# A change to a kernel

A Trainium2 kernel in raw Bass. Each change is traced through the code before it is run; then its result is given, and at the end why.

## The inputs

From the reference program:

~~~python
kernel_name = 'mk_gnn_ffn_d4_gnn_r16_3dbe13'
~~~

The reference program's inputs, by name, type and shape:

~~~text
x: float32 [3125, 256]
src: int32 [50000]
dst: int32 [50000]
edge_attr_3: float32 [50000, 3]
L0_gnn_W0: float32 [256, 256]
L0_gnn_b0: float32 [256]
L0_gnn_g0: float32 [256]
L0_gnn_beta0: float32 [256]
L0_gnn_W1: float32 [256, 256]
L0_gnn_b1: float32 [256]
L0_gnn_g1: float32 [256]
L0_gnn_beta1: float32 [256]
L0_ffn_gate_w: float32 [256, 8]
L0_ffn_gate_b: float32 [8]
L0_ffn_w1: float32 [8, 256, 1024]
L0_ffn_b1: float32 [8, 1024]
L0_ffn_w2: float32 [8, 1024, 256]
L0_ffn_b2: float32 [8, 256]
L1_gnn_W1: float32 [256, 512]
L1_gnn_b1: float32 [512]
L1_gnn_g1: float32 [512]
L1_gnn_be1: float32 [512]
L1_gnn_W2: float32 [512, 512]
L1_gnn_b2: float32 [512]
L1_gnn_g2: float32 [512]
L1_gnn_be2: float32 [512]
L1_gnn_W3: float32 [512, 256]
L1_gnn_b3: float32 [256]
L1_ffn_Wg: float32 [256, 8]
L1_ffn_bg: float32 [8]
L1_ffn_bias: float32 [8]
L1_ffn_W1: float32 [8, 256, 512]
L1_ffn_b1: float32 [8, 512]
L1_ffn_W2: float32 [8, 512, 256]
L1_ffn_b2: float32 [8, 256]
L2_gnn_W: float32 [256, 256]
L2_gnn_a_src: float32 [8, 32]
L2_gnn_a_dst: float32 [8, 32]
L2_gnn_edge_W: float32 [256, 3]
L2_gnn_edge_b: float32 [256]
L2_gnn_bias: float32 [256]
L2_ffn_Wr: float32 [256, 8]
L2_ffn_br: float32 [8]
L2_ffn_W1: float32 [8, 256, 256]
L2_ffn_b1: float32 [8, 256]
L2_ffn_g1: float32 [8, 256]
L2_ffn_be1: float32 [8, 256]
L2_ffn_m1: float32 [8, 256]
L2_ffn_v1: float32 [8, 256]
L2_ffn_W2: float32 [8, 256, 256]
L2_ffn_b2: float32 [8, 256]
L2_ffn_g2: float32 [8, 256]
L2_ffn_be2: float32 [8, 256]
L2_ffn_m2: float32 [8, 256]
L2_ffn_v2: float32 [8, 256]
L2_ffn_Wo: float32 [8, 256, 256]
L2_ffn_bo: float32 [8, 256]
L3_gnn_W: float32 [256, 256]
L3_gnn_att_src: float32 [4, 64]
L3_gnn_att_dst: float32 [4, 64]
L3_gnn_bias: float32 [256]
L3_ffn_Wg: float32 [256, 8]
L3_ffn_bg: float32 [8]
L3_ffn_W1: float32 [8, 256, 512]
L3_ffn_b1: float32 [8, 512]
L3_ffn_W2: float32 [8, 512, 256]
L3_ffn_b2: float32 [8, 256]
~~~

## The kernel

This version passes the check below. Parts that the changes do not touch are left out, as marked.

~~~python
import numpy as np
import concourse.bass as bass
from concourse import mybir
F32, I32, BF16 = mybir.dt.float32, mybir.dt.int32, mybir.dt.bfloat16
F16 = mybir.dt.float16
ALU, ACT, AX = mybir.AluOpType, mybir.ActivationFunctionType, mybir.AxisListType
ds = bass.ds
P = 128
NODES, D = 3125, 256
B = 125
NBLK = NODES // B
EDGES = 50000
SC = -(-EDGES // P)
EXP = 8
URS = {0: 512, 1: 256, 3: 256}
UNITS = {0: EXP, 1: (2 * NODES + EXP * (URS[1] - 1)) // URS[1], 3: (2 * NODES + EXP * (URS[3] - 1)) // URS[3]}
STEPS = {l: -(-NODES // URS[l]) for l in URS}
SPARE = max(UNITS[l] * URS[l] for l in URS)
CLEAR = 4 * P
AWAY = SPARE + NODES
assert SPARE % CLEAR == 0
CAP = 489
TU = 5
# ... lines 24 to 30 stand in the diff
PIECES = ((0, 408), (408, 406), (814, 406), (1220, 405))
# ... lines 32 to 37 stand in the diff
PF = 8
RT = 16
NBANK = 8
BW = RT + RT // NBANK
BIG = float(2.0 ** 100)
XW = NBLK * D
# ... lines 44 to 46 left out
C_ID, C_IOTA, C_STRICT, C_UPTO, C_ONE, C_TILE, C_EPS = 0, 128, 256, 381, 506, 634, 634 + NT1
# ... lines 48 to 75 left out
        self.eng, self.sem, self.n, self.i, self.per, self.k = eng, sem, 0, None, 0, 0
# ... lines 77 to 91 left out
def hold(eng, sem, value):
    eng.wait_ge(sem, value)
    eng.nop(nofuse=True)
# ... lines 95 to 100 left out
    def sb(self, name, shape, dtype):
        return self.nc.alloc_sbuf_tensor(self.name(name), shape, dtype)
    def psum(self, name):
        return self.nc.alloc_psum_tensor(self.name(name), [P, 512], F32)
    def sem(self, name):
        return self.nc.alloc_semaphore(self.name(name))
def build(nc, a, out, upto=99):
    m = Mem(nc)
    sb = m.sb
    m.X = sb("x_res", [B, XW], F32)
    m.bufa = sb("bufa", [P, BUFW], F32)
    m.bufb = sb("bufb", [P, BUFW], F32)
    m.cst = sb("cst", [P, C_END], F32)
# ... lines 114 to 117 left out
    m.dinv_row = m.scratch[:, 0:NODES]
# ... lines 119 to 121 left out
    m.build_tab = sb("build_tab", [1, NT1 // 16 * BTW], I32)
    m.build_ends = sb("build_ends", [1, 64], I32)
    m.fresh = sb("fresh", [P, NT], F32)
    m.slots = sb("slots", [P, NT1], I32)
    m.seg = sb("seg", [P, 128], F32)
    m.bounds = sb("bounds", [1, 64], I32)
    m.small = sb("small", [P, 1400], F32)
# ... lines 129 to 136 stand in the diff
    m.passed = nc.dram_tensor("passed", (NT // EG, P, EG * D), F32, kind="Internal").ap()
    m.tokens = nc.dram_tensor("tokens", (AWAY + 2 * NBLK * P, D), F32, kind="Internal").ap()
    m.answers = nc.dram_tensor("answers", (SPARE, D), F32, kind="Internal").ap()
    m.units = sb("units", [1, UNITS[1]], I32)
    m.ldram = nc.dram_tensor("edges", (P * NT1 + SC, PF), F32, kind="Internal").ap()
    m.lsorted = nc.dram_tensor("edges_sorted", (P * (NT + NT1), PF), F32, kind="Internal").ap()
# ... lines 143 to 147 left out
    m.moved = 0
    m.block_regs = {}
    X, XN = m.X, m.bufb[:B, 0:XW]
    H, other = m.bufa[:B, 0:XW], m.bufa[:B, XW:2 * XW]
    aggT = lambda q: m.bufb[:, XW + q * NODES:XW + (q + 1) * NODES]
    rows_of = lambda k: XN[:, k * D:(k + 1) * D]
    ring = Ring([m.bufa[:, i * KS * CC:(i + 1) * KS * CC].rearrange("p (k w) -> p k w", k=KS) for i in range(3)])
    r = Ranks(m)
    rank_tables(nc, m, r)
    for l in range(2):
        with nc.cleanup_on_exit():
            rest = m.bufa[:, 3 * KS * CC:]
# ... lines 160 to 192 left out
def load(nc, m):
    with nc.cleanup_on_exit():
        loaded = m.sem("loaded")
        with nc.Block() as block:
            @block.sync
# ... lines 198 to 211 stand in the diff
            pool.wait_ge(moved, 16 * tiles)
    return also
def split_nodes(v, link, x, block, low, t, whole):
    link(v.tensor_scalar(t, x, 1.0 / B, None, ALU.mult))
    link(v.tensor_copy(whole, t))
# ... lines 217 to 228 left out
def bin_edges(nc, m):
    C = SC
    with nc.cleanup_on_exit():
        sb, sem = m.sb, m.sem
        names = ["key", "sid", "hi", "lo", "shi", "slo", "far", "weight", "onehot", "scan", "tmp", "rank", "zero",
                 "slot", "pair"]
        W = {n: m.bufa[:, i * C:(i + 1) * C] for i, n in enumerate(names)}
# ... lines 236 to 245 left out
        cnt, tot, tiles, tstart, base, ti, none = (bt[:, 64 * i:64 * i + NBIN] for i in range(7))
# ... lines 247 to 258 left out
        XN = m.bufb[:B, 0:XW]
        ps, pd, pq = m.psum("ps"), m.psum("pd"), m.psum("pq")
        iota = m.cst[:, C_IOTA:C_IOTA + NBLK]
        edges_in, attr_in, rest_in, filled, steps = (
            sem(n) for n in ("edges_in", "attr_in", "rest_in", "filled", "steps"))
        counted, prefixed, prefilled, blank, blanked = (
            sem(n) for n in ("counted", "prefixed", "prefilled", "blank", "blanked"))
        hot, hot_used, sent, listed, slotted, packed = (
            sem(n) for n in ("hot", "hot_used", "sent", "listed", "slotted", "packed"))
# ... lines 268 to 271 left out
        with nc.Block() as block:
            @block.sync
            def _(sp):
                sp.dma_start(keyi, m.a["by_dst"]).then_inc(edges_in, 16)
                sp.dma_start(sidi, m.a["by_src"]).then_inc(edges_in, 16)
# ... lines 277 to 285 left out
                sp.wait_ge(blank, 1)
# ... lines 287 to 306 left out
            def _(pe):
                pe.wait_ge(counted, 1)
                pe.matmul(ps[:, 0:NBIN], m.cst[:, C_BELOW:C_BELOW + P], cnt, start=True, stop=True)
                pe.matmul(ps[:, 64:64 + NBIN], m.cst[:, C_ONE:C_ONE + P], cnt, start=True,
                          stop=True).then_inc(prefixed, 1)
                for i, (lo, hi, c, n) in enumerate(hots):
                    tgt = pd if lo == "slo" else pq
                    pe.wait_ge(hot, i + 1)
                    for q in range(n):
                        mm = pe.matmul(tgt[:B, 0:NBLK], hotl[:, i % 4 * 4 + q, :], hoth[:, i % 4 * 4 + q, :],
                                       start=(c + q == 0), stop=(c + q == C - 1))
                    mm.then_inc(hot_used, 1)
            @block.scalar
            def _(act):
# ... lines 321 to 323 left out
                act.activation(m.dinv, pq[:B, 0:NBLK], ACT.Sqrt, bias=m.cst[:B, C_ONE:C_ONE + 1]).then_inc(rooted, 1)
            @block.vector
            def _(v):
                link = Chain(v, steps).link
                fv = fill.rearrange("p (c f) -> p c f", f=PF)
                link(v.memset(fill, 0.0))
                link(v.memset(fv[:, :, 6:7], -BIG))
                v.memset(fv[:, :, 1:2], -1.0).then_inc(filled, 1)
                v.memset(zeros, 0.0).then_inc(blank, 1)
                v.memset(W["rank"], 0.0)
# ... lines 334 to 339 stand in the diff
                link(v.tensor_copy(W["key"], keyi))
                split_nodes(v, link, W["key"], W["hi"], W["lo"], W["tmp"], iq)
                link(v.tensor_scalar(W["far"], W["sid"], float(GSRC), None, ALU.is_ge))
                link(v.tensor_scalar(W["weight"], W["far"], 511.0, 1.0, ALU.mult, ALU.add))
                for b in range(NBLK):
                    link(v.scalar_tensor_tensor(W["onehot"], W["hi"], float(b), W["weight"], ALU.is_equal, ALU.mult))
                    link(v.tensor_tensor_scan(W["scan"], W["onehot"], W["zero"], 0.0, ALU.add, ALU.add))
                    v.tensor_copy(packed_cnt[:, b:b + 1], W["scan"][:, C - 1:C])
                    link(v.scalar_tensor_tensor(W["tmp"], W["hi"], float(b), W["scan"], ALU.is_equal, ALU.mult))
# ... lines 349 to 354 left out
                v.tensor_copy(pairs[:, :, 1], ci9).then_inc(counted, 1)
# ... lines 356 to 375 left out
                    link(v.tensor_tensor(W["slot"], W["slot"], W["tmp"], ALU.add))
                link(v.tensor_tensor(W["slot"], W["slot"], W["rank"], ALU.add))
                link(v.tensor_copy(iq, W["slot"]))
# ... lines 379 to 382 left out
                link(v.scalar_tensor_tensor(W["slot"], W["tmp"], float(NT1), W["scan"], ALU.mult, ALU.add))
                link(v.tensor_scalar(W["tmp"], m.cst[:, C_TILE:C_TILE + C], float(P * NT1), None, ALU.add))
                link(v.scalar_tensor_tensor(W["tmp"], W["hi"], float(NBLK), W["tmp"], ALU.is_ge, ALU.mult))
                link(v.tensor_tensor(W["slot"], W["slot"], W["tmp"], ALU.add))
                v.tensor_copy(m.slots[:, 0:C], W["slot"]).then_inc(slotted, 1)
                v.tensor_copy(payv[:, :, 0].bitcast(I32), sidi).then_inc(packed, 1)
                v.tensor_copy(payv[:, :, 1], W["lo"]).then_inc(packed, 1)
# ... lines 390 to 468 left out
                for i, (lo, hi, c, n) in enumerate(hots):
# ... lines 470 to 472 left out
                    v.tensor_tensor(hotl[:, at0:at0 + n, :],
                                    m.cst[:, C_IOTA:C_IOTA + B].unsqueeze(1).broadcast_to([P, n, B]),
                                    W[lo][:, c:c + n].unsqueeze(2).broadcast_to([P, n, B]), ALU.is_equal)
                    v.tensor_tensor(hoth[:, at0:at0 + n, :], iota.unsqueeze(1).broadcast_to([P, n, NBLK]),
                                    W[hi][:, c:c + n].unsqueeze(2).broadcast_to([P, n, NBLK]),
                                    ALU.is_equal).then_inc(hot, 1)
                v.wait_ge(hot_used, len(hots))
                link(v.tensor_scalar(m.degmax, pd[:B, 0:NBLK], 1.0, None, ALU.max))
                v.reciprocal(m.rdeg, m.degmax)
                v.tensor_scalar(m.own, m.degmax, -1.0, 1.0, ALU.mult, ALU.add)
                v.wait_ge(rooted, 1)
                v.tensor_copy(m.deg, pq[:B, 0:NBLK])
                v.reciprocal(m.dinv, m.dinv)
def build_adjacency(nc, m):
    lst = fields(m)
    NR, NS = 6, 4
    with nc.cleanup_on_exit():
        sem = m.sem
        space = Arena(m.bufa)
# ... lines 492 to 502 stand in the diff
        with nc.Block() as block:
            @block.vector
            def _(v):
                for j in range(13):
                    o = v.tensor_scalar(count[:, j * B:(j + 1) * B + (j == 12)], m.cst[:, C_IOTA:C_IOTA + B + (j == 12)],
                                        float(j * B), None, ALU.add)
                o.then_inc(counted, 1)
                v.wait_ge(counted, 1)
                for t in range(NT1):
                    if t % 4 == 0:
                        if t >= 8:
                            v.wait_ge(summed, t - 4)
                        v.tensor_tensor(hot[:, t % 8:t % 8 + 4, :],
                                        m.cst[:, C_IOTA:C_IOTA + P].unsqueeze(1).broadcast_to([P, 4, P]),
                                        lst[:, t:t + 4, 1].unsqueeze(2).broadcast_to([P, 4, P]),
                                        ALU.is_equal).then_inc(hot_ready, 1)
                    if t >= NR:
                        v.wait_ge(summed, t - NR + 1)
                    v.tensor_scalar(wide[:, t % NR, :], count[:, :], lst[:, t, 7:8], None,
                                    ALU.is_equal).then_inc(wide_ready, 1)
            @block.tensor
            def _(pe):
                regs = [pe.alloc_register(f"build{q}") for q in range(16)]
                for t in range(NT1):
                    if t % 16 == 0:
                        pe.load(regs, m.build_tab[0:1, t // 16 * BTW:t // 16 * BTW + 16])
                        at = [pe.snap(r, min_val=0, max_val=2048) for r in regs]
# ... lines 530 to 537 stand in the diff
                                       start=False, stop=False, skip_group_check=True)
                    mm.then_inc(summed, 1)
# ... lines 540 to 548 stand in the diff
                    if k >= NS:
                        act.wait_ge(stored[k % NS], k // NS * 16)
                    hold(act, summed, act.value_load(m.build_ends[0:1, k:k + 1], min_val=1, max_val=NT1))
                    for j, (c, w) in enumerate(PIECES):
                        o = act.activation(stage[:, k % NS, c:c + w], piece(k, j), ACT.Copy)
                    o.then_inc(taken, 1)
                    if k + 2 < NBIN:
                        act.wait_ge(taken, k + 1)
# ... lines 557 to 583 stand in the diff
def layernorm(nc, m, src, dst, also=None):
    with nc.cleanup_on_exit():
        sem = m.sem
        st = m.small[:B, 0:6 * NBLK]
        f = st.rearrange("p (t s) -> p s t", s=6)
        mean, var, dif, std, inv, nb = [m.small[:B, 200 + 32 * i:200 + 32 * i + NBLK] for i in range(6)]
        steps, var_ready, std_ready = sem("steps"), sem("var_ready"), sem("std_ready")
        with nc.Block() as block:
            if also:
                also(block)
            @block.vector
            def _(v):
                c = Chain(v, steps)
# ... lines 597 to 627 left out
def over(eng, total, ring, *stages):
# ... lines 629 to 631 left out
    def step(i, g):
# ... lines 633 to 655 left out
class Arena:
    def __init__(self, view):
        self.view, self.at = view, 0
    def take(self, parts, shape, dtype=F32):
        n = int(np.prod(shape))
        half = dtype in (BF16, F16)
        cols = (n + 1) // 2 if half else n
        v = self.view[:parts, self.at:self.at + cols]
        self.at += cols
        assert self.at <= self.view.shape[1]
        if half:
            v = v.bitcast(dtype)[:, 0:n]
        if len(shape) == 2:
            v = v.rearrange("p (a b) -> p a b", b=shape[1])
        return v
def fields(m, n=NT1):
    return m.list[:, 0:n * PF].rearrange("p (c f) -> p c f", f=PF)
def pool_gathers(pool, m, free, unit, table, rows, gathered, stored=None):
    lst = fields(m, NT)
    for t in range(NT):
        g = t // EG
        if t % EG == 0:
            pool.wait_ge(free, g * unit + unit)
# ... lines 679 to 690 left out
def tile_onehots(v, m, lst, i, g, onehot, hot_ready):
# ... lines 692 to 694 left out
    o.then_inc(hot_ready, 1)
def vector_onehots(v, numbers, lst, i, g, onehot, hot_ready):
    v.tensor_tensor(onehot[:, ring(g), :], numbers.unsqueeze(1).broadcast_to([P, EG, B]),
                    lst[:, ds(i * RT + g * EG, EG), 1].unsqueeze(2).broadcast_to([P, EG, B]),
                    ALU.is_equal).then_inc(hot_ready, 1)
# ... lines 700 to 719 left out
class Ranks:
    def __init__(self, m):
        space = Arena(m.scratch)
        self.base, self.first, self.rows = space.take(B, [NT1]), space.take(P, [NT1]), space.take(P, [NT1])
        tables = space.at
        self.at, self.row, self.x, self.y = (space.take(P, [NT1]) for _ in range(4))
        self.pick = space.take(B, [2 * GROUPS1 - 1])
        space.at = tables
        self.lows, self.member, self.parts = (
            space.take(P, [4 * P], BF16), space.take(NBLK, [NT1]), space.take(NBLK, [5 * P]))
def rank_tables(nc, m, r):
    with nc.cleanup_on_exit():
        sem = m.sem
        steps, lifted, turned, sent = (sem(n) for n in ("steps", "lifted", "turned", "sent"))
        before, based, tabled, member, expanded = (
            sem(n) for n in ("before", "based", "tabled", "member", "expanded"))
# ... lines 736 to 741 left out
        with nc.Block() as block:
# ... lines 743 to 749 left out
            def _(pe):
# ... lines 751 to 763 left out
                for k in range(1, 3):
                    mm = pe.matmul(pe3[k][:, 0:NT1], r.parts[:, k * P:(k + 1) * P], r.member, start=True, stop=True)
                mm.then_inc(expanded, 1)
            @block.scalar
            def _(act):
                act.wait_ge(turned, 1)
                act.activation(r.lows[:Q], plow[:Q, 0:4 * P], ACT.Copy).then_inc(lifted, 1)
# ... lines 771 to 875 left out
def place_ranks(v, m, r, ps, lst, link):
# ... lines 877 to 897 left out
    own = m.small[:, 500:501]
# ... lines 899 to 903 left out
def norm_linear(nc, m, XN, wdram, wide, evac, keep=None, also=None):
    with nc.cleanup_on_exit():
        sb, sem = m.sb, m.sem
        X = m.X
# ... lines 908 to 913 left out
        steps, var_ready, std_ready = sem("steps"), sem("var_ready"), sem("std_ready")
# ... lines 915 to 998 left out
def gates(nc, m, l, LG, coef):
    G = NBLK * EXP
    with nc.cleanup_on_exit():
        sem = m.sem
# ... lines 1003 to 1016 left out
        steps, shifted, exped, picked, counted = (sem(n) for n in ("steps", "shifted", "exped", "picked", "counted"))
        UR, NS = URS.get(l), STEPS.get(l)
# ... lines 1019 to 1202 left out
    steps = m.sem("steps")
# ... lines 1204 to 1222 left out
def unit_experts(nc, m, l, also=None):
    F, func, U, UR = FFN[l]["F"], FFN[l]["act"], UNITS[l], URS[l]
    FC, TT = F // P, UR // P
    NS = 2 if l == 0 else 3
    with nc.cleanup_on_exit():
        sem = m.sem
        wide, more = Arena(m.bufa), Arena(m.bufb)
# ... lines 1230 to 1242 left out
        rows_of = lambda table, u: table[u * UR:(u + 1) * UR, :].rearrange("(t p) w -> p t w", p=P)
# ... lines 1244 to 1341 left out
        sb, sem = m.sb, m.sem
# ... lines 1343 to 1391 left out
def dense_experts(nc, m, XT, coef, Y):
    F, func = FFN[2]["F"], FFN[2]["act"]
    FC = F // P
    with nc.cleanup_on_exit():
        sb, sem = m.sb, m.sem
        w1 = [m.bufb[:, k * 2 * F:(k + 1) * 2 * F].rearrange("p (c f) -> p c f", c=2) for k in range(2)]
        wm, w2 = ([sb(f"{n}_{k}", [P, FC, w], F32) for k in range(2)] for n, w in (("wm", F), ("w2", D)))
        space = Arena(m.bufa[:, 2 * NODES:])
# ... lines 1400 to 1406 left out
        scaled, steps, variances, stds = sem("scaled"), sem("steps"), sem("variances"), sem("stds")
        with nc.Block() as block:
# ... lines 1409 to 1423 left out
            def _(pe):
                pe.sem_inc(y_ready, YR)
                pe.sem_inc(ready2, 2 * FC)
                def expert(e, k):
# ... lines 1428 to 1447 left out
                    def output(c, half):
                        t0, tn = HALVES[half]
                        pe.wait_ge(done2, ((e * CH + c) * 2 + half) * FC + 2 * FC)
                        for t in range(tn):
                            pe.wait_ge(y_done, (e * CH + c) * TU + (t0 + t + 1 if t0 + t else YB))
                            for f in range(FC):
                                mm = pe.matmul(psy[(t0 + t) % 4][:B, 0:D], ht2[half][:, f, t * B:(t + 1) * B],
# ... lines 1455 to 1462 left out
            def _(act):
# ... lines 1464 to 1470 left out
                with act.Fori(0, EXP) as e:
                    def layer(n, src, ready, credit, dst, done, u, half):
                        w = HALVES[half][1] * B
                        for f in range(FC):
                            hold(act, ready, u * FC + (f + 1 + credit))
                            act.activation(dst[half][:, f, 0:w], src[f][:, 0:w], func,
                                           bias=sc[:, 2 * n + 1, ds(e * FC + f, 1)],
                                           scale=sc[:, 2 * n, ds(e * FC + f, 1)]).then_inc(done, 1)
# ... lines 1479 to 1514 left out
class Ring:
    def __init__(self, places):
        self.places, self.n = places, len(places)
    def of(self, s):
        return self.places[s % self.n]
def chunk_width(c):
    return min(CC, NODES - c * CC)
def dense_features(nc, m, adram, x, ring, take, also=None, beside=None):
    STEPS_N = NCH * (NBLK // KS)
    per = NBLK // KS
    with nc.cleanup_on_exit():
        sem = m.sem
        acc = [[m.psum(f"acc{k}{q}") for q in range(2)] for k in range(2)]
        loaded = [sem(f"loaded{k}") for k in range(ring.n)]
        used, taken = sem("used"), sem("taken")
        with nc.Block() as block:
# ... lines 1531 to 1542 left out
            def _(pe):
                for s in range(STEPS_N):
# ... lines 1545 to 1547 left out
                    if u == 0 and c >= 2:
                        pe.wait_ge(taken, c - 1)
                    for kk in range(KS):
# ... lines 1551 to 1553 left out
                        for q in range(2):
                            mm = pe.matmul(acc[c % 2][q][:, 0:w], x(k)[:, q * P:(q + 1) * P], ring.of(s)[:B, kk, 0:w],
                                           start=(k == 0), stop=(k == NBLK - 1))
                    mm.then_inc(used, 1)
# ... lines 1558 to 1560 left out
def plain_take(out):
    def program(block, acc, used, taken, per):
        @block.scalar
        def _(act):
            for c in range(NCH):
                w = chunk_width(c)
                act.wait_ge(used, per * (c + 1))
                for q in range(2):
                    o = act.activation(out(q)[:, c * CC:c * CC + w], acc[c % 2][q][:, 0:w], ACT.Copy)
                o.then_inc(taken, 1)
    return program
def scaled_take(m, out, bias=None):
    def program(block, acc, used, taken, per):
        scaled = m.sem("scaled")
        @block.vector
        def _(v):
            for c in range(NCH):
                w = chunk_width(c)
                v.wait_ge(used, per * (c + 1))
                for q in range(2):
                    o = v.tensor_tensor(out(q)[:, c * CC:c * CC + w], acc[c % 2][q][:, 0:w],
                                        m.dinv_row[:, c * CC:c * CC + w], ALU.mult)
                    if q == 0 and bias is not None:
                        o.then_inc(scaled, 1)
                o.then_inc(taken, 1)
        if bias is not None:
            @block.scalar
            def _(act):
                for c in range(NCH):
                    w = chunk_width(c)
                    for q in range(2):
                        act.wait_ge(scaled if q == 0 else taken, c + 1)
                        here = out(q)[:, c * CC:c * CC + w]
                        act.activation(here, here, ACT.Identity, bias=bias[:, q:q + 1])
    return program
def dense_rows(nc, m, adram, x, ring, also=None):
    STEPS_N = NCH * (NBLK // KS)
    per = NBLK // KS
    with nc.cleanup_on_exit():
        sem = m.sem
        acc = [[m.psum(f"acc{k}{j}") for j in range(4)] for k in range(2)]
        loaded = [sem(f"loaded{k}") for k in range(ring.n)]
        used, taken, based = sem("used"), sem("taken"), sem("based")
        with nc.Block() as block:
# ... lines 1605 to 1607 left out
            def _(sp):
                for s in range(STEPS_N):
                    c, u = divmod(s, per)
                    w = chunk_width(c)
                    if s >= ring.n:
                        sp.wait_ge(used, s - ring.n + 1)
# ... lines 1614 to 1616 left out
            def _(pe):
                for s in range(STEPS_N):
                    c, u = divmod(s, per)
                    pe.wait_ge(loaded[s % ring.n], s // ring.n * 16 + 16)
                    if u == 0 and c >= 2:
                        pe.wait_ge(taken, c - 1)
                    for kk in range(KS):
                        k = u * KS + kk
                        for j in range(chunk_width(c) // B):
                            mm = pe.matmul(acc[c % 2][j][:B, 0:D], ring.of(s)[:B, kk, j * B:(j + 1) * B], x(k),
                                           start=(k == 0), stop=(k == NBLK - 1))
                    mm.then_inc(used, 1)
            @block.vector
            def _(v):
# ... lines 1631 to 1634 left out
                for c in range(NCH):
                    v.wait_ge(used, per * (c + 1))
                    for j in range(chunk_width(c) // B):
                        t = c * 4 + j
                        here = m.X[:, t * D:(t + 1) * D]
                        o = v.scalar_tensor_tensor(here, acc[c % 2][j][:B, 0:D], m.dinv[:, t:t + 1], here, ALU.mult,
                                                   ALU.add)
                    o.then_inc(taken, 1)
class Turn:
    def __init__(self, nc, m, ring, stage):
        self.m, self.ring, self.stage = m, ring, stage
        self.pt = [m.psum(f"pt{k}") for k in range(4)]
        self.turned, self.lifted, self.mended, self.blank = (
            m.sem(n) for n in ("turned", "lifted", "mended", "blank"))
# ... lines 1649 to 1660 left out
    def programs(self, block, used):
        m, stage = self.m, self.stage
        NSTEP = NCH * (NBLK // KS)
        @block.vector
        def _(v):
            fixes = 0
            for k in range(2):
                v.memset(stage[k][96:, :, :], 0.0).then_inc(self.blank, 1)
            v.wait_ge(self.blank, 2)
            for s in range(NSTEP):
# ... lines 1671 to 1674 left out
                for kk in range(KS):
                    n, k = s * KS + kk, u * KS + kk
                    v.wait_ge(self.turned, n + 1)
                    here = stage[s % 2][:B, 0:n4, kk * B:(kk + 1) * B]
                    o = v.tensor_copy(here, self.pt[n % 4][:B, 0:n4 * B].rearrange("p (j b) -> p j b", b=B))
                    o.then_inc(self.lifted, 1)
                    if k // 4 == c:
                        v.wait_ge(self.lifted, n + 1)
                        here = stage[s % 2][:B, k % 4, kk * B:(kk + 1) * B]
# ... lines 1684 to 1686 left out
        def _(pool):
            fixes = 0
            for s in range(NSTEP):
                c, u = divmod(s, NBLK // KS)
                n4 = chunk_width(c) // B
                pool.wait_ge(self.lifted, (s + 1) * KS)
# ... lines 1693 to 1696 left out
                pool.dma_start(m.by_src[c * 4:c * 4 + n4, :, u * KS * B:(u + 1) * KS * B].rearrange("j p w -> p j w"),
                               stage[s % 2][:, 0:n4, :]).then_inc(self.stored[s % 2], 16)
            for k in range(2):
                pool.wait_ge(self.stored[k], 16 * ((NSTEP - k + 1) // 2))
def sage_linear(nc, m, l, aggT, H):
    at = row_at(f"L0_gnn_b{l}")
    bias = m.rows[:B, at:at + D]
    with nc.cleanup_on_exit():
        sem = m.sem
        w = m.sb("w", [P, 2, D], F32)
        ps = [m.psum(f"ps{i}") for i in range(TU)]
        w_in, product, taken = sem("w_in"), sem("product"), sem("taken")
        with nc.Block() as block:
# ... lines 1710 to 1713 left out
            def _(pe):
                pe.wait_ge(w_in, 16)
                for t in range(NBLK):
                    if t >= TU:
                        pe.wait_ge(taken, t - TU + 1)
                    for h in range(2):
                        mm = pe.matmul(ps[t % TU][:B, 0:D], aggT(h)[:, t * B:(t + 1) * B], w[:, h, :], start=(h == 0),
                                       stop=(h == 1))
                    mm.then_inc(product, 1)
            @block.vector
            def _(v):
                for t in range(NBLK):
                    v.wait_ge(product, t + 1)
                    v.scalar_tensor_tensor(H[:, t * D:(t + 1) * D], ps[t % TU][:B, 0:D], m.rdeg[:, t:t + 1], bias,
                                           ALU.mult, ALU.add).then_inc(taken, 1)
def sage_norm(nc, m, l, H, other, XN):
    layernorm(nc, m, H, H)
    with nc.cleanup_on_exit():
        steps, affine, gate = (m.sem(n) for n in ("steps", "affine", "gate"))
# ... lines 1733 to 1747 left out
def gcn_scales(nc, m, XN):
    with nc.cleanup_on_exit():
        sem = m.sem
        diag = m.bufa[:B, 0:NODES]
        ps = [m.psum(f"ps{c}") for c in range(NCH)]
        spread_out, ready = sem("spread_out"), sem("ready")
        with nc.Block() as block:
            @block.vector
            def _(v):
                for t in range(NBLK):
                    v.tensor_scalar(diag[:, t * B:(t + 1) * B], m.cst[:B, C_ID:C_ID + B], m.dinv[:, t:t + 1], None,
                                    ALU.mult).then_inc(ready, 1)
                for t in range(NBLK):
                    here = XN[:, t * D:(t + 1) * D]
                    v.tensor_scalar(here, here, m.dinv[:, t:t + 1], None, ALU.mult)
            @block.tensor
            def _(pe):
                for c in range(NCH):
                    pe.wait_ge(ready, min(NBLK, 4 * c + 4))
                    w = chunk_width(c)
                    pe.matmul(ps[c][:, 0:w], m.cst[:B, C_ONE:C_ONE + P], diag[:, c * CC:c * CC + w], start=True,
                              stop=True).then_inc(spread_out, 1)
            @block.scalar
            def _(act):
                for c in range(NCH):
                    w = chunk_width(c)
                    act.wait_ge(spread_out, c + 1)
                    act.activation(m.dinv_row[:, c * CC:c * CC + w], ps[c][:, 0:w], ACT.Copy)
def gcn(nc, m, XN):
    bns = m.small[:, 400:416]
    lower, upper = m.bufb[:, 0:XW], m.bufb[:, XW:2 * XW]
    rows_of = lambda half: lambda k: half[:B, k * D:(k + 1) * D]
    slot = lambda view, i: view[:, i * KS * CC:(i + 1) * KS * CC].rearrange("p (k w) -> p k w", k=KS)
# ... lines 1781 to 1787 stand in the diff
    halves = m.bufb[:B, 0:2 * XW].rearrange("p (h t w) -> p h t w", h=2, w=D)
    bn_linear(nc, m, HT, bns, "L1_gnn_W2", HID, lambda t: halves[:, :, t, :])
    for half, src in enumerate((lower, upper)):
        out = m.bufa if half == 0 else m.bufb
        bias = m.cols[:, col_at("L1_gnn_b2") + 2 * half:][:, 0:2]
        with nc.cleanup_on_exit():
            extra = m.sb("slot", [P, KS * CC], F32)
# ... lines 1795 to 1805 stand in the diff
        ps = [m.psum(f"ps{i}") for i in range(8)]
        w_in, ready, lifted = m.sem("w_in"), m.sem("ready"), m.sem("lifted")
        with nc.Block() as block:
            @block.sync
            def _(sp):
                sp.dma_start(w[:, :, :], m.a[wname]).then_inc(w_in, 16)
            @block.tensor
            def _(pe):
                pe.wait_ge(w_in, 16)
                with pe.Fori(0, CH) as c:
                    for half, (t0, tn) in enumerate(HALVES):
                        for f in range(4):
                            pe.wait_ge(lifted, c * 8 + (half * 4 + f + 1))
                            for h in range(2):
                                mm = pe.matmul(ps[half * 4 + f][:, 0:tn * B], w[:, h, f * P:(f + 1) * P],
                                               src[:, ds(c * (TU * B) + (h * NODES + t0 * B), tn * B)],
                                               start=(h == 0), stop=(h == 1))
                            mm.then_inc(ready, 1)
            @block.scalar
            def _(act):
                act.sem_inc(lifted, 8)
                with act.Fori(0, CH) as c:
                    for half, (t0, tn) in enumerate(HALVES):
# ... lines 1829 to 1833 left out
def batch_stats(nc, m, HT, n, bns):
    with nc.cleanup_on_exit():
# ... lines 1836 to 1838 left out
        steps, var_ready, std_ready = m.sem("steps"), m.sem("var_ready"), m.sem("std_ready")
# ... lines 1840 to 1864 left out
def bn_linear(nc, m, HT, bns, wname, wide, dst):
    with nc.cleanup_on_exit():
# ... lines 1867 to 1869 left out
        w_in, staged, product, taken = m.sem("w_in"), m.sem("staged"), m.sem("product"), m.sem("taken")
        with nc.Block() as block:
# ... lines 1872 to 1884 left out
            def _(pe):
                pe.wait_ge(w_in, 16)
                for t in range(NBLK):
                    pe.wait_ge(staged, t + 1)
                    if t >= TU:
                        pe.wait_ge(taken, t - TU + 1)
                    for f in range(4):
                        mm = pe.matmul(ps[t % TU][:B, 0:wide], st[:, t % TU, f * B:(f + 1) * B], w[:, f, :],
                                       start=(f == 0), stop=(f == 3))
                    mm.then_inc(product, 1)
            @block.vector
            def _(v):
                for t in range(NBLK):
# ... lines 1898 to 1901 left out
                    v.tensor_scalar(dst(t), y, m.dinv[:, t:t + 1], None, ALU.mult).then_inc(taken, 1)
def gat(nc, m, l, XN):
    H = 8 if l == 2 else 4
    C = D // H
    W = D + H
    HB = m.bufa[:B, 0:NBLK * W]
    hb3 = HB.rearrange("p (t w) -> p t w", w=W)
# ... lines 1909 to 1920 left out
    with nc.cleanup_on_exit():
        steps, tables = m.sem("steps"), m.sem("tables")
        ready = m.sem("ready")
        tmp = m.bufb[:B, 0:XW]
        with nc.Block() as block:
            @block.vector
            def _(v):
                c = Chain(v, steps)
                tv = tmp.rearrange("p (t w) -> p t w", w=D)
                c.link(v.tensor_tensor(tv, hb3[:, :, 0:D], vec[0], ALU.mult))
                v.tensor_reduce(asrc, tmp.rearrange("p (q c) -> p q c", c=C), AX.X, ALU.add).then_inc(ready, 1)
                v.wait_ge(ready, 1)
                c.link(v.tensor_tensor(tv, hb3[:, :, 0:D], vec[1], ALU.mult))
                c.link(v.tensor_reduce(self_e, tmp.rearrange("p (q c) -> p q c", c=C), AX.X, ALU.add))
                c.link(v.tensor_scalar(hb3[:, :, D:W], t3(self_e), 1.0, None, ALU.mult))
                if l == 3:
                    c.link(v.tensor_tensor(self_e, self_e, asrc, ALU.add))
                    v.scalar_tensor_tensor(self_e, self_e, 0.2, self_e, ALU.mult, ALU.max)
# ... lines 1939 to 1951 stand in the diff
        segment_weights(nc, m, H, alpha, None, Arena(m.bufa))
        edge_messages(nc, m, H, alpha, None, acc)
    else:
        tops = m.bufb[:, NT * H:2 * NT * H]
        edge_sums(nc, m, H, HB, W, alpha)
        segment_weights(nc, m, H, alpha, tops, None)
        edge_messages(nc, m, H, alpha, tops, acc)
        join_self(nc, m, H, hb3, self_e, acc3)
    with nc.cleanup_on_exit():
        steps, squared, rooted = m.sem("steps"), m.sem("squared"), m.sem("rooted")
        inv = m.small[:B, 0:NBLK * H]
        o = m.bufa[:B, 0:XW]
        ov = o.rearrange("p (t w) -> p t w", w=D)
        ss = m.small[:B, 700:700 + NBLK]
        with nc.Block() as block:
            @block.vector
            def _(v):
                c = Chain(v, steps)
# ... lines 1970 to 1994 left out
def edge_scores(nc, m, H, HB, W, alpha):
    lst = fields(m, NT)
    C = D // H
    with nc.cleanup_on_exit():
        sb, sem, psum = m.sb, m.sem, m.psum
        space = Arena(m.bufb[:, NT * 8:])
# ... lines 2001 to 2008 left out
        pw = [nc.alloc_psum_tensor(m.name(f"pw{i}"), [P, 2, 512], F32) for i in range(2)]
        pt = [nc.alloc_psum_tensor(m.name(f"pt{i}"), [P, 1024], BF16) for i in range(2)]
        pr = [pt[i][:, EG * P:].bitcast(F32) for i in range(2)]
        hot_ready, turned, lifted = sem("hot_ready"), sem("turned"), sem("lifted")
        spread_done, combined = sem("spread_done"), sem("combined")
        enc_sums, enc_done = sem("enc_sums"), sem("enc_done")
        w_in, made, steps, scored = sem("w_in"), sem("made"), sem("steps"), sem("scored")
        gathered, stored = ([sem(f"{n}{g}") for g in range(RING)] for n in ("gathered", "stored"))
        with nc.Block() as block:
# ... lines 2018 to 2026 left out
            def _(v):
                v.tensor_scalar(identb, m.cst[:, C_ID:C_ID + P], 1.0, None, ALU.mult).then_inc(made, 1)
                v.sem_inc(combined, 2)
                v.sem_inc(scored, RING)
# ... lines 2031 to 2036 left out
                def combine(i, g):
# ... lines 2038 to 2049 left out
                    v.tensor_reduce(part[:, ring(g), :], enc[:, q0:q0 + EG, :].rearrange("p k (h c) -> p k h c", c=C),
                                    AX.X, ALU.add).then_inc(steps, 1)
                    v.wait_ge(steps, i * (2 * RING) + (2 * g + 1))
                    v.tensor_tensor(s3, s3, part[:, ring(g), :], ALU.add).then_inc(steps, 1)
                    v.wait_ge(steps, i * (2 * RING) + (2 * g + 2))
# ... lines 2055 to 2062 left out
            def _(pe):
                pe.sem_inc(turned, RING)
                pe.sem_inc(enc_sums, 4)
                pe.wait_ge(w_in, 16)
                pe.wait_ge(made, 1)
                def transposes(i, g):
                    pe.wait_ge(hot_ready, i * RING + (g + 1))
# ... lines 2070 to 2072 left out
                    pe.transpose(pr[g % 2][:EG * PF, 0:P], rec[:, ring(g), :].rearrange("p c f -> p (c f)"),
                                 m.cst[:, C_ID:C_ID + P]).then_inc(turned, 1)
# ... lines 2075 to 2083 left out
                def spreads(i, g):
                    pe.wait_ge(lifted, i * RING + (g + 3))
                    for j in range(g * EG, (g + 1) * EG):
                        if j % 2 == 0:
                            hold(pe, combined, i * (RT // 2) + (j // 2 + 1))
                        mm = pe.matmul(pw[j // 2 % 2][:, j % 2, 0:W], onehotT[:, j, :],
                                       HB[:, ds(blocks[j % EG] * W, W)], start=True, stop=True)
                        if j % 2:
                            mm.then_inc(spread_done, 1)
# ... lines 2093 to 2095 left out
            def _(act):
                act.sem_inc(lifted, 2)
                act.sem_inc(enc_done, 2)
                def lift(i, g):
# ... lines 2100 to 2102 left out
                    act.activation(onehotT[:, ring(g), :].rearrange("p c e -> p (c e)"), pt[g % 2][:B, 0:EG * P],
                                   ACT.Copy).then_inc(lifted, 1)
# ... lines 2105 to 2112 left out
def edge_sums(nc, m, H, HB, W, alpha):
    lst = fields(m, NT)
    with nc.cleanup_on_exit():
        sem = m.sem
        space = Arena(m.bufb[:, NT * 8:])
# ... lines 2118 to 2124 left out
        made, numbered, hot_ready, turned, lifted = (
            sem(n) for n in ("made", "numbered", "hot_ready", "turned", "lifted"))
        spread_done, combined, scored = sem("spread_done"), sem("combined"), sem("scored")
        gathered, stored = ([sem(f"{n}{g}") for g in range(RING)] for n in ("gathered", "stored"))
        with nc.Block() as block:
# ... lines 2130 to 2136 left out
            def _(v):
                v.tensor_scalar(identb, m.cst[:, C_ID:C_ID + P], 1.0, None, ALU.mult).then_inc(made, 1)
                v.tensor_copy(numbers, m.cst[:, C_IOTA:C_IOTA + B]).then_inc(numbered, 1)
                v.wait_ge(numbered, 1)
                v.sem_inc(combined, 2)
                v.sem_inc(scored, RING)
# ... lines 2143 to 2159 left out
            def _(pe):
                pe.sem_inc(turned, RING)
                pe.sem_inc(spread_done, RING)
                pe.wait_ge(made, 1)
                def transposes(i, g):
                    pe.wait_ge(hot_ready, i * RING + (g + 1))
# ... lines 2166 to 2169 left out
                def spreads(i, g):
# ... lines 2171 to 2173 left out
                    for q in range(EG):
                        mm = pe.matmul(pw[g % 2][:, q * H:(q + 1) * H], onehotT[:, g * EG + q, :],
                                       HB[:, ds(blocks[q] * W + D, H)], start=True, stop=True)
                    mm.then_inc(spread_done, 1)
                over_groups(pe, (spreads, 0), (transposes, 2))
            @block.scalar
            def _(act):
                act.sem_inc(lifted, 2)
                def lift(i, g):
                    act.wait_ge(turned, i * RING + (g + 1 + RING))
                    act.wait_ge(spread_done, i * RING + (g + 1))
                    act.activation(onehotT[:, ring(g), :].rearrange("p c e -> p (c e)"), pt[g % 2][:B, 0:EG * P],
                                   ACT.Copy).then_inc(lifted, 1)
                over_groups(act, (lift, 0))
def segment_weights(nc, m, H, alpha, tops, spare):
    low = fields(m, NT)[:, :, 1]
    N = NBLK * H
    NP = N // 2
    a3 = alpha.rearrange("p (t h) -> p t h", h=H)
    with nc.cleanup_on_exit():
        sem = m.sem
        space, rowspace = Arena(m.bufb[:, NT * 8:]), Arena(m.scratch)
# ... lines 2196 to 2201 left out
        R = rowspace.take(NP, [4 * 2, P])
        tails, heads, firsts, lasts = (R[:, 2 * k:2 * k + 2, :] for k in range(4))
        joined, single, au, bu, ad, bd, cu, cd = (rowspace.take(NP, [2, P]) for _ in range(8))
        pr, pc = [m.psum(f"pr{c}") for c in range(2)], m.psum("pc")
        steps, edged, swept, fell, gotten = (sem(n) for n in ("steps", "edged", "swept", "fell", "gotten"))
        turned, taken, carried, back, spread_in = (
# ... lines 2208 to 2314 left out
def join_self(nc, m, H, hb3, self_e, acc3):
    C = D // H
# ... lines 2317 to 2319 left out
        top, both = (m.small[:B, 700 + N * k:700 + N * k + N] for k in range(2))
        none = m.small[:B, 1000:1000 + NBLK]
        steps, shifted, exped = m.sem("steps"), m.sem("shifted"), m.sem("exped")
# ... lines 2323 to 2349 left out
def edge_messages(nc, m, H, alpha, tops, acc):
    lst = fields(m, NT)
    C = D // H
    W = D + 8
    a3 = alpha.rearrange("p (t h) -> p t h", h=H)
    with nc.cleanup_on_exit():
        sem = m.sem
        space = Arena(m.bufa[:, NBLK * (D + H):])
# ... lines 2358 to 2360 left out
        ps = nc.alloc_psum_tensor(m.name("ps"), [P, NBANK * 512], F32)
        hot_ready, msg_ready, summed, taken, free = (
            sem(n) for n in ("hot_ready", "msg_ready", "summed", "taken", "free"))
        loaded = [sem(f"loaded{g}") for g in range(RING)]
        bank = lambda b: ps[:B, b % NBANK * 512:b % NBANK * 512 + W]
# ... lines 2366 to 2480 left out
~~~

## The check

Each version is built for the chip and then run in the instruction-level simulator with its race detector on. The run must end, and the outputs must be finite and agree with the reference within bounds. A version can fail by a data race, a semaphore race, a deadlock, NaN or inf, wrong values, a read of memory that it has not written, or a refusal by the build. The simulator fills memory that was never written with NaN and refuses most reads of bytes that still belong to an earlier tile. The race detector takes semaphore waits and drains, with what follows from them, as order. Queue order serves between TensorE's matmuls and transposes, except in the row-tile case below; on another engine it does not order a compute instruction's write after an earlier compute instruction's read, whatever the distance. It also counts as data races, when nothing orders them, two engines on one PSUM bank and 32-partition quadrant, reads included; two matmuls from different row tiles of one tiling mode into one bank and quadrant; and two Pool instructions in which different Q7 cores both read or both write the same 16 partitions, the cores being counted from each operand's start partition. A wait on an engine's compute instruction covers its earlier compute instructions. Most reads of SBUF or PSUM bytes last written under another tensor's name are refused, padding included.

## Change 1, to the kernel above

~~~diff
--- before.py
+++ after.py
@@ -24,7 +24,9 @@
 NTMIN = EDGES // P + NBLK
 NT = 416
 EU = 8
+EVEN = 112
 GSRC = 13 * B
+ACOLS = 2 * GSRC
 NBIN = 2 * NBLK
 NT1 = 448
 BTW = 16 + 8
@@ -32,6 +34,7 @@
 CC = 4 * B
 NCH = -(-NODES // CC)
 KS = 5
+DSTEPS = NCH * (NBLK // KS)
 EG = EU // 2
 assert NTMIN <= NT and NT % EU == 0
 assert EDGES // P + NBIN <= NT1 and NT1 % 16 == 0
@@ -129,8 +132,8 @@
     m.weight = [m.small[:B, 200 + 32 * k:200 + 32 * k + NBLK] for k in range(2)]
     m.answer_row, m.token_row = ([m.small[:, at + 32 * k:at + 32 * k + NBLK].bitcast(I32) for k in range(2)]
                                  for at in (264, 328))
-    m.degrees = sb("degrees", [B, 5 * 32], F32)
-    m.deg, m.degmax, m.rdeg, m.dinv, m.own = (m.degrees[:, 32 * k:32 * k + NBLK] for k in range(5))
+    m.degrees = sb("degrees", [P, 5 * 32], F32)
+    m.deg, m.degmax, m.rdeg, m.dinv, m.own = (m.degrees[:B, 32 * k:32 * k + NBLK] for k in range(5))
     m.by_dst = nc.dram_tensor("by_dst", (NBLK, P, 2 * GSRC), F32, kind="Internal").ap()
     m.by_src = nc.dram_tensor("by_src", (NBLK, P, 2 * GSRC), F32, kind="Internal").ap()
     m.tablea = {h: nc.dram_tensor(f"tablea{h}", (NODES, D + h), F32, kind="Internal").ap() for h in (4, 8)}
@@ -198,14 +201,17 @@
             def _(sp):
                 sp.dma_start(m.cst[:, :], m.a["consts"]).then_inc(loaded, 16)
                 sp.wait_ge(loaded, 16)
-def move_records(m, tiles):
-    def also(block, used):
+def move_records(m, tiles, steps=0):
+    def also(block, used=None):
         c0 = m.moved
         m.moved = c0 + tiles
         moved = m.sem("moved")
         @block.gpsimd
         def _(pool):
             for c in range(c0, c0 + tiles):
+                step = (c - c0) * steps // tiles
+                if step:
+                    pool.wait_ge(used, step)
                 pool.indirect_dma_start(
                     out=m.lsorted, out_offset=bass.IndirectOffsetOnAxis(ap=m.slots[:, c:c + 1], axis=0),
                     in_=m.list[:, c * PF:(c + 1) * PF], in_offset=None).then_inc(moved, 16)
@@ -334,6 +340,7 @@
                 v.memset(W["zero"], 0.0)
                 v.memset(W["slot"], 0.0)
                 v.memset(none, 0.0)
+                v.memset(m.degrees[96:, 32:32 + NBLK], 0.0)
                 link(v.memset(pay, 0.0))
                 v.wait_ge(edges_in, 32)
                 v.tensor_copy(W["sid"], sidi)
@@ -492,11 +499,10 @@
         wide = space.take(P, [NR, GSRC + 1], BF16)
         hot = space.take(P, [8, P], BF16)
         stage = space.take(P, [NS, GSRC])
-        diag = space.take(B, [2, B])
         count = Arena(m.bufb[:, XW:]).take(P, [GSRC + 1], F16)
         ps = nc.alloc_psum_tensor(m.name("ps"), [P, 8 * 512], F32)
-        counted, hot_ready, wide_ready, summed, taken, free, joined = (
-            sem(n) for n in ("counted", "hot_ready", "wide_ready", "summed", "taken", "free", "joined"))
+        counted, hot_ready, wide_ready, summed, taken, free, cleared = (
+            sem(n) for n in ("counted", "hot_ready", "wide_ready", "summed", "taken", "free", "cleared"))
         stored = [sem(f"stored{k}") for k in range(NS)]
         piece = lambda k, j: ps[:, k % 2 * 2048 + j * 512:k % 2 * 2048 + j * 512 + PIECES[j][1]]
         own = lambda k: (k // 2) // 13 == k % 2
@@ -530,8 +536,7 @@
                     if t % 4 == 0:
                         pe.wait_ge(hot_ready, t // 4 + 1)
                     if t % 2 == 0:
-                        need = t // 16 * BTW + 16 + t % 16 // 2
-                        hold(pe, free, pe.value_load(m.build_tab[0:1, need:need + 1], min_val=1, max_val=NBIN))
+                        pe.wait_ge(cleared, t // 2 + 1)
                     pe.wait_ge(wide_ready, t + 1)
                     for j, (c, w) in enumerate(PIECES):
                         mm = pe.matmul(ps[:, ds(at[t % 16] + j * 512, w)], hot[:, t % 8, :], wide[:, t % NR, c:c + w],
@@ -540,9 +545,17 @@
             @block.scalar
             def _(act):
                 def clear(k):
+                    d = k // 2 % 13 * B if own(k) else ACOLS
                     for j, (c, w) in enumerate(PIECES):
-                        o = act.activation(piece(k, j), m.cst[:, 0:w], ACT.Copy, scale=0.0)
-                    o.then_inc(free, 1)
+                        here = piece(k, j)
+                        lo, hi = min(max(d - c, 0), w), min(max(d + B - c, 0), w)
+                        for x, y in ((0, lo), (hi, w)):
+                            if x < y:
+                                act.activation(here[:, x:y], m.cst[:, 0:y - x], ACT.Copy, scale=0.0)
+                        if lo < hi:
+                            act.activation(here[:, lo:hi], m.cst[:, C_ID + c + lo - d:C_ID + c + hi - d], ACT.Copy,
+                                           scale=m.degrees[:, 32 + k // 2:33 + k // 2])
+                    act.sem_inc(free, 1)
                 for k in range(2):
                     clear(k)
                 for k in range(NBIN):
@@ -557,27 +570,15 @@
                         clear(k + 2)
             @block.gpsimd
             def _(pool):
-                n = 0
-                for k in range(NBIN):
-                    if own(k):
-                        b = k // 2
-                        c = b % 13 * B
-                        pool.wait_ge(taken, k + 1)
-                        here = stage[:B, k % NS, c:c + B]
-                        pool.tensor_scalar(diag[:, n % 2, :], m.cst[:B, C_ID:C_ID + B], m.degmax[:, b:b + 1], None,
-                                           ALU.mult).then_inc(joined, 1)
-                        pool.wait_ge(joined, 2 * n + 1)
-                        pool.tensor_tensor(here, here, diag[:, n % 2, :], ALU.add).then_inc(joined, 1)
-                        n += 1
+                for h in range(NT1 // 2):
+                    need = h // 8 * BTW + 16 + h % 8
+                    hold(pool, free, pool.value_load(m.build_tab[0:1, need:need + 1], min_val=1, max_val=NBIN))
+                    pool.sem_inc(cleared, 1)
             @block.sync
             def _(sp):
-                n = 0
                 for k in range(NBIN):
                     b, g = k // 2, k % 2
                     sp.wait_ge(taken, k + 1)
-                    if own(k):
-                        n += 1
-                        sp.wait_ge(joined, 2 * n)
                     sp.dma_start(m.by_dst[b, :, g * GSRC:(g + 1) * GSRC], stage[:, k % NS, :]).then_inc(stored[k % NS], 16)
                 for k in range(NS):
                     sp.wait_ge(stored[k], 16 * ((NBIN - k + NS - 1) // NS))
@@ -1781,7 +1782,7 @@
     gcn_scales(nc, m, XN)
     vT = m.bufb[:, XW:XW + 2 * NODES]
     dense_features(nc, m, m.by_src, rows_of(lower), Ring([slot(m.bufa, i) for i in range(4)]),
-                   scaled_take(m, lambda q: vT[:, q * NODES:(q + 1) * NODES]), move_records(m, 160))
+                   scaled_take(m, lambda q: vT[:, q * NODES:(q + 1) * NODES]), move_records(m, 112, DSTEPS))
     HT = lambda f: m.bufa[:, f * NODES:(f + 1) * NODES]
     feature_linear(nc, m, vT, "L1_gnn_W1", m.cols[:, col_at("L1_gnn_b1"):][:, 0:4], m.bufa[:, 0:4 * NODES])
     batch_stats(nc, m, HT, 1, bns)
@@ -1795,11 +1796,12 @@
             dense_features(nc, m, m.by_src, rows_of(src),
                            Ring([slot(m.bufa[:, 2 * NODES:], 0), slot(m.bufa[:, 2 * NODES:], 1), slot(extra, 0)]),
                            scaled_take(m, lambda q, out=out: out[:, q * NODES:(q + 1) * NODES], bias),
-                           move_records(m, 160 if half == 0 else NT1 - m.moved))
+                           move_records(m, 112, DSTEPS))
     HT = lambda f: (m.bufa if f < 2 else m.bufb)[:, f % 2 * NODES:(f % 2 + 1) * NODES]
     batch_stats(nc, m, HT, 2, bns)
     bn_linear(nc, m, HT, bns, "L1_gnn_W3", D, lambda t: upper[:B, t * D:(t + 1) * D])
-    dense_rows(nc, m, m.by_src, rows_of(upper), Ring([slot(m.bufa, i) for i in range(4)]))
+    dense_rows(nc, m, m.by_src, rows_of(upper), Ring([slot(m.bufa, i) for i in range(4)]),
+               move_records(m, NT1 - m.moved, DSTEPS))
 def feature_linear(nc, m, src, wname, bias, dst):
     with nc.cleanup_on_exit():
         w = m.sb("w", [P, 2, HID], F32)
@@ -1939,13 +1941,14 @@
             @block.sync
             def _(sp):
                 rowsa = m.tablea[H].rearrange("(t p) w -> p t w", p=B)
-                sp.dma_start(rowsa[:, :, 0:D], hb3[:, :, 0:D]).then_inc(tables, 16)
+                sp.dma_start(rowsa[0:EVEN, :, 0:D], hb3[0:EVEN, :, 0:D]).then_inc(tables, 16)
+                sp.dma_start(rowsa[EVEN:B, :, 0:D], hb3[EVEN:B, :, 0:D]).then_inc(tables, 16)
                 if l == 2:
                     sp.dma_start(m.list[:, 0:NT * PF], m.lsorted[0:P * NT, :].rearrange("(p c) f -> p (c f)", p=P)
                                  ).then_inc(tables, 16)
                 sp.wait_ge(ready, 1)
                 sp.dma_start(rowsa[:, :, D:W], t3(asrc)).then_inc(tables, 16)
-                sp.wait_ge(tables, 48 if l == 2 else 32)
+                sp.wait_ge(tables, 64 if l == 2 else 48)
     assert m.moved == NT1
     if l == 2:
         edge_scores(nc, m, H, HB, W, alpha)
~~~

### Trace

1. The hunks in order.
 - Constants: `EVEN = 112`, `ACOLS = 2 * GSRC` = 3250, `DSTEPS` = 7 * 5 = 35.
 - `m.degrees` grows from B to P rows; its five views stay at B rows.
 - `move_records` gains `steps` and waits on `used`.
 - `bin_edges` adds a memset of degrees rows 96..127, columns 32..56.
 - `build_adjacency`: `diag` and `joined` go, `cleared` comes. PE waits on `cleared`. ACT's `clear` writes zeros or a scaled identity and signals `free` by `act.sem_inc`. Pool relays `free` to `cleared`. The sync queue loses its `joined` wait.
 - `gcn`: moves become 112, 112, 112 and the remainder, the last beside `dense_rows`.
 - `gat`: one table DMA becomes two, counts 48/32 become 64/48.

2. Degrees rows. Does anything read unwritten rows 125..127? The new scale reads `m.degrees[:, 32 + k // 2:33 + k // 2]` on 128 partitions. The memset writes rows 96..127 of columns 32..56, and `m.degmax` is written later by VectorE on rows 0..124. Column 32 + 24 = 56 is the last, and is covered. The memset and the later degmax write are on one engine; between them stand linked instructions and waits on VectorE's own semaphore, beginning with `link(v.memset(pay, 0.0))`. A wait on a compute instruction covers the earlier compute instructions of its engine, so these are ordered. The start partition 96 is a quadrant boundary. Closed.

3. The new `clear`, ranges. k=0: `own(0)` is 0 == 0, true, so d = 0. Piece 0 has c=0, w=408: lo=0, hi=125. Zeros go to 125..407 and `cst[:, C_ID:C_ID+125]` scaled by column 32 goes to 0..124. k=1: 0 == 1 is false, d=3250, so lo = min(3250 - c, w) = w for every piece and the whole piece is zeroed. Middle, k=6: b=3, d=375. Piece 0: lo=375, hi=408, source C_ID+0..33. Piece 1, c=408: lo=0, hi=92, source C_ID+33..125. The two parts join to 125 columns. Last own bin, k=49: b=24, d=11*125=1375, inside piece 3 at 155..280. The source index stays in the identity. Partition p gets degmax[p] at column d+p, which is the removed Pool addition. Rows 125..127 get scale 0. The ranges close.

4. The increment of `free`. Old: `o.then_inc(free, 1)` on the last activation, which fires on that instruction's completion and covers ACT's earlier ones. New: up to three activations per piece, then `act.sem_inc(free, 1)`. Is this a completion signal for the activations? The Trainium skill's PSUM page separates engine instructions from sequencer-only ones, semaphore ops among the latter, and states that the sequencer waits only for dispatch: an increment there can fire while the engine work is in flight, unless it sits on the producing instruction or on a drain. No drain and no ACT wait on the last activation stand between that activation and the `sem_inc`. So `free` can reach 1 while the write of bank 3 columns 0..404 is in progress.

5. Does anything downstream restore order? For h=0 Pool holds on `free` at the loaded need, at least 1, then `pool.sem_inc(cleared, 1)`. PE does `pe.wait_ge(cleared, 1)`, and it also waits for `hot_ready` and `wide_ready`, both VectorE's. It then issues matmuls into `ps[:, ds(at + j * 512, w)]`, j=0..3, banks 0..3 for bin 0. The chain ACT, Pool, PE starts at the sequencer increment and carries no completion of the activations. VectorE's increments say nothing about them either; VectorE waits on `counted` and `summed` only. Bank 3 is therefore written by ACT (clear) and by TensorE (matmul) on the same partitions with nothing between.

6. Same for a middle trip. For k=10, ACT copies bin 10 out, the copy increments `taken`, ACT waits `act.wait_ge(taken, 11)`, then `clear(12)` writes banks 0..3 and increments `free` from the sequencer. That wait covers only instructions before `clear(12)`. PE may use bin 12 once `free` is 13. Before that, ACT also has to run `clear(12)`'s activations, and no later completed ACT instruction is waited for. The last clear, k=49, has the same shape. The fault recurs for every bin.

7. The relay itself. Pool's `hold` is a wait and a nop, and then a sequencer increment with no engine work before it: no data of Pool's own depends on it. h runs 0..223 and PE waits at t even for t // 2 + 1, up to 224. `need = h // 8 * BTW + 16 + h % 8` equals the old t // 16 * BTW + 16 + t % 16 // 2 for t = 2h. Every `free` up to 50 is issued by ACT, whose progress hangs on `summed` as before. No cycle appears.

8. Nonzero seed. PE accumulates with `start=False` onto what ACT wrote. Does the has_written bit matter now? By the skill's PSUM page a matmul without first_mm overwrites where the bit is clear, and the only seed that is safe either way is 0. Earlier `bin_edges` matmuls use `start=True` on a few columns of their bank, for instance `ps[:, 0:NBIN]` and then `ps[:, 64:64 + NBIN]`, the second clearing the first's bits. If a bank of that kind becomes bank 0 here, columns 0..63 of bin 0 have clear bits and the first matmul drops that part of block 0's diagonal. After bins 0 and 1 the full pieces have been written and the bits are set, so at most bin 0 (bin 1 has no seed) is hit. Bank placement, and whatever ran on those banks in left-out lines, are not printed; this is a second possible fault, of kind wrong values.

9. Stage and output DMA. With the Pool write gone, `stage` is written only by ACT, whose last activation increments `taken`; the DMA waits `taken` k+1, and ACT waits on `stored[k % NS]` before reuse. Removing the `joined` wait leaves nothing open.

10. Moves. Three times 112 is 336, and `NT1 - m.moved` = 112. `(c - c0) * 35 // 112` is 0 at the start, 17 at 56, and 111*35//112 = 34 at the last, below the 35 increments of `used`. `used` comes from matmuls. Total 448 meets `assert m.moved == NT1`. The call of `also` in `dense_rows` is left out; `used=None` defaults, and its argument there cannot be read.

11. `gat`. Rows 0..111 and 112..124 cover B. For l=2 there are four DMAs, 64; for l=3 three, 48. Each wait is the full total, so sharing the semaphore is harmless. The column ranges 0:D and D:W are disjoint. The read of `lsorted` follows the moves, whose block waits on `moved`. Closed.

12. Weighing. Steps 4 to 6 give an unordered pair of ACT and TensorE writes on one bank and quadrant, present for every bin and independent of values. Step 8 depends on bank placement and would show only in outputs compared at the end. The forecast is a data race in `build_adjacency`, between `clear`'s activations and the first matmuls of the bin. The remaining doubt is whether the builder gives `sem_inc` on ACT a completion meaning, which no printed line shows.

Verdict before the run: it fails with a data race (chance of passing: 23 in 100).

### Result

The version failed with a data race.

~~~text
PsumBankConflict: PSUM bank conflict (core 0): PE WRITE(ps_47) and the earlier Activation WRITE(ps_47) both use PSUM bank 0, partitions 0-31, and nothing orders them: the earlier instruction is Activation instruction #4 and engine PE is only synchronized with Activation instructions through #2.
Prior Instruction I-18228 : ACT Activation out=[dt.float32@ps_47_set:[[4096, 128], [1, 125]]] in=[dt.float32@cst_4_set:[[1253, 128], [1, 125]], 0, dt.float32@degrees_19_set+32:[[160, 128], [1, 1]], 0] func=ActivationFunctionType.Copy 
Current Instruction I-4909 :  PE Matmult out=[dt.float32@ps_47_set:R[PE_tmp_4907][[4096, 128], [1, 408]]] in=[dt.bfloat16@bufa_2_set:[[25700, 128], [1, 408]], dt.bfloat16@bufa_2_set+9756:[[25700, 128], [1, 128]]] start_tensor_calc=False stop_tensor_calc=False tile_size=(128, 128) tile_position=(0, 0) 
~~~

## Trying a fix

Steps 4 and 5 found it: the ACT write of ps_47, 125 columns scaled from degrees+32, is the diagonal of clear(0), and PE's 408-column matmul meets it in bank 0. The last activation must increment free. Step 8's seed also needs written bits, so PE primes those columns first.

~~~diff
--- before.py
+++ after.py
@@ -502,6 +502,6 @@
         count = Arena(m.bufb[:, XW:]).take(P, [GSRC + 1], F16)
         ps = nc.alloc_psum_tensor(m.name("ps"), [P, 8 * 512], F32)
-        counted, hot_ready, wide_ready, summed, taken, free, cleared = (
-            sem(n) for n in ("counted", "hot_ready", "wide_ready", "summed", "taken", "free", "cleared"))
+        counted, hot_ready, wide_ready, summed, taken, free, cleared, primed = (
+            sem(n) for n in ("counted", "hot_ready", "wide_ready", "summed", "taken", "free", "cleared", "primed"))
         stored = [sem(f"stored{k}") for k in range(NS)]
         piece = lambda k, j: ps[:, k % 2 * 2048 + j * 512:k % 2 * 2048 + j * 512 + PIECES[j][1]]
@@ -529,4 +529,6 @@
             @block.tensor
             def _(pe):
+                pe.matmul(ps[:, 0:B], m.cst[:, C_ID:C_ID + P], m.cst[:, C_ID:C_ID + B], start=True,
+                          stop=True).then_inc(primed, 1)
                 regs = [pe.alloc_register(f"build{q}") for q in range(16)]
                 for t in range(NT1):
@@ -552,9 +554,10 @@
                         for x, y in ((0, lo), (hi, w)):
                             if x < y:
-                                act.activation(here[:, x:y], m.cst[:, 0:y - x], ACT.Copy, scale=0.0)
+                                o = act.activation(here[:, x:y], m.cst[:, 0:y - x], ACT.Copy, scale=0.0)
                         if lo < hi:
-                            act.activation(here[:, lo:hi], m.cst[:, C_ID + c + lo - d:C_ID + c + hi - d], ACT.Copy,
-                                           scale=m.degrees[:, 32 + k // 2:33 + k // 2])
-                    act.sem_inc(free, 1)
+                            o = act.activation(here[:, lo:hi], m.cst[:, C_ID + c + lo - d:C_ID + c + hi - d], ACT.Copy,
+                                               scale=m.degrees[:, 32 + k // 2:33 + k // 2])
+                    o.then_inc(free, 1)
+                act.wait_ge(primed, 1)
                 for k in range(2):
                     clear(k)
~~~

Every piece issues at least one activation, so o is the last write of clear and its increment covers the earlier ones; Pool relays that order to PE. The priming matmul sets the bits of columns 0 to 124 before ACT overwrites its data, and bin 0 then sets the rest. New risks are one more semaphore and an objection to the closed group before start=False. A fault elsewhere in the change may have been hidden. Chance of passing: 84 in 100.

The patched version passed the check.

The run confirms that the increment on the last activation, relayed by Pool, closes the race in the simulator; the patched version was not run on a chip. The patch cures the fault and keeps the Pool relay. No run tested the priming hunk alone, so its need is not proven; it gives up the freedom of `clear(0)` to start before PE's first matmul. No other printed place needs mending.

## Why change 1 failed

The rule that decides the case starts from the Trainium skill's PSUM page: semaphore ops run on the sequencer, which waits for earlier instructions only to be dispatched. So the increment must sit on the producing instruction, on a later compute instruction of its engine or on a drain, or follow a drain or a wait that covers that instruction's completion. Before the change, `o.then_inc(free, 1)` stood on the last activation and covered the earlier ones.

A chip is exposed too: the page says ACT against TensorE on one bank and quadrant at the same time raises `PSUM_COLLISION`, and the colliding ScalarE write is mostly dropped. Whether the two would overlap in time there is not run.

The trace in hindsight. Step 4 decided it, and step 5 followed the missing order to PE. The message names bank 0, where those steps took bank 3 as the example; both lie in the same unordered clear.

Step 8 is true but incomplete in "columns 0..63 of bin 0 have clear bits": the second matmul sets only 64..113 (`NBIN` is 50), so if that bank becomes bank 0, columns 114..124 of the 125 seeded ones are clear too. Whether the fault occurs depends on the state that earlier matmuls left, and so on unprinted bank placement; no run showed it. The patched version does not depend on that state: one matmul with `start=True` sets the bits of columns 0..124, and ACT waits on `primed` before it writes the seed.

The recurrence in every bin, which steps 6 and 12 state, rests on unprinted `build_tab` values and is not run. The pass settles step 10's doubt about `used` in `dense_rows`.

To carry over. When a semaphore increment moves from the last PSUM-writing activation to a separate `sem_inc`, check for a drain or completion wait between them. When a zero PSUM seed becomes nonzero, check which matmul set the has_written bits of exactly those columns.
